# A change to a kernel

A Trainium2 kernel in raw Bass. Each change is traced through the code before it is run; then its result is given, and at the end why.

## The inputs

From the reference program:

~~~python
kernel_name = 'mk_decoder_preln_d1_seqx_r2_da12f2'
~~~

The reference program's inputs, by name, type and shape:

~~~text
x: float32 [8, 224, 512]
ctx_768: float32 [8, 750, 384]
L0_attn_w_qkv: float32 [2048, 512]
L0_attn_w_gated: float32 [1024, 512]
L0_attn_w_proj: float32 [512, 1024]
L0_attn_decay: float32 [8]
L0_xattn_Wq: float32 [512, 512]
L0_xattn_Wk: float32 [384, 512]
L0_xattn_Wv: float32 [384, 512]
L0_xattn_Wo: float32 [512, 512]
L0_xattn_bo: float32 [512]
L0_ffn_w1: float32 [2048, 512]
L0_ffn_b1: float32 [2048]
L0_ffn_w2: float32 [512, 2048]
L0_ffn_b2: float32 [512]
L0_ffn_gamma: float32 [512]
L0_ffn_beta: float32 [512]
~~~

## The kernel

This version passes the check below. Parts that the changes do not touch are left out, as marked.

~~~python
from contextlib import ExitStack
import numpy as np
import concourse.bass as bass
from concourse import mybir
F32 = mybir.dt.float32
F32R = mybir.dt.float32r
BF16 = mybir.dt.bfloat16
ALU = mybir.AluOpType
ACT = mybir.ActivationFunctionType
AX = mybir.AxisListType
NB, T, D = 8, 224, 512
TT = 112
H = 8
DK, DV = 64, 128
SC, DC = 750, 384
ST = 125
NST = SC // ST
KC = D // 128
CC = DC // 128
# ... lines 20 to 26 left out
NBIT = 8
# ... lines 28 to 37 left out
def build(nc, x, ctx_t, wa, wp, wb, w1, w2, decay, bo, b1, b2, gamma, beta, ident, xpos, bits, out):
    g_scr = nc.dram_tensor("g_scr", (NB, 128, H, T), F32, kind="Internal").ap()
    pw_scr = nc.dram_tensor("pw_scr", (H, T + TT), F32, kind="Internal").ap()
    x1_scr = nc.dram_tensor("x1_scr", (NB, T, D), F32, kind="Internal").ap()
    x2_scr = nc.dram_tensor("x2_scr", (NB, T, D), F32, kind="Internal").ap()
    x2_flat = x2_scr.rearrange("b t d -> (b t) d").rearrange("(n p) d -> n p d", p=128)
    out_flat = out.rearrange("b t d -> (b t) d").rearrange("(n p) d -> n p d", p=128)
    stack = ExitStack()
    with stack:
        def alloc(into, name, shape, dt):
            return into.enter_context(nc.sbuf_tensor(name, shape, dt))
        def sem(name):
            return stack.enter_context(nc.semaphore(name))
# ... lines 51 to 53 left out
        idn = alloc(stack, "idn", [128, 128], F32)
# ... lines 55 to 60 left out
        xb = alloc(pa, "xb", [TT, 2, D], F32)
# ... lines 62 to 68 left out
        tab = alloc(pa, "tab", [128, 4, KC, T], F32)
# ... lines 70 to 95 left out
        pw_bit = nrm_rows[0:1, 0:NBIT * H].rearrange("p (b h) -> p b h", b=NBIT)
        pw_dec = nrm_rows[0:1, 64:64 + NBIT * H].rearrange("p (b h) -> p b h", b=NBIT)
        pw_exp = nrm_rows[0:1, 128:128 + NBIT * H].rearrange("p (b h) -> p b h", b=NBIT)
# ... lines 99 to 103 left out
        wb_hi = alloc(pw, "wb_hi", [128, 14, 512], F32R)
        wb_lo = alloc(pw, "wb_lo", [128, 14, 512], F32R)
        w1_q = alloc(pw, "w1_q", [128, KC, HID], BF16)
        w2_q = alloc(pw, "w2_q", [128, HC, D], BF16)
        wq_inv = alloc(pw, "wq_inv", [128, 2], F32)
        w_mean = alloc(pw, "w_mean", [128, 2], F32)
        pa2 = ExitStack()
        w_raw = alloc(pa2, "w_raw", [128, 2, 2048], F32)
        wp_hi = alloc(pa2, "wp_hi", [128, H, 512], F32R)
        wp_lo = alloc(pa2, "wp_lo", [128, H, 512], F32R)
        g_in = alloc(pa2, "g_in", [128, 2, H, T], F32)
        g_hi = alloc(pa2, "g_hi", [128, 2, H, T], F32R)
        g_lo = alloc(pa2, "g_lo", [128, 2, H, T], F32R)
        xr = alloc(pa2, "xr", [TT, 2, D], F32)
        xo = alloc(pa2, "xo", [TT, 2, D], F32)
        w_t1 = alloc(pa2, "w_t1", [128, 2048], F32)
        ones = alloc(pa2, "ones", [128, 128], F32)
        pa2.close()
        pb = ExitStack()
        bo_b = alloc(pb, "bo_b", [TT, D], F32)
        xc = alloc(pb, "xc", [TT, 2, D], F32)
        xs = alloc(pb, "xs", [TT, 2, D], F32)
        xn2 = alloc(pb, "xn2", [TT, 2, D], F32)
        yt_hi = alloc(pb, "yt_hi", [128, KC, T], F32R)
        yt_lo = alloc(pb, "yt_lo", [128, KC, T], F32R)
        q_hi = alloc(pb, "q_hi", [128, KC, T], F32R)
        q_lo = alloc(pb, "q_lo", [128, KC, T], F32R)
        k_hi = alloc(pb, "k_hi", [128, KC, SC], F32R)
        k_lo = alloc(pb, "k_lo", [128, KC, SC], F32R)
        v_cat = alloc(pb, "v_cat", [ST, NST, 4, 4, DK], F32R)
        ctx_raw = alloc(pb, "ctx_raw", [128, CC, SC], F32)
        o_f = alloc(pb, "o_f", [128, KC, T], F32)
        o_tmp = alloc(pb, "o_tmp", [128, T], F32)
        r_b = alloc(pb, "r_b", [128, KC, T], F32)
        r_x = alloc(pb, "r_x", [TT, 2, H, DK], F32)
        small2 = alloc(pb, "small2", [TT, 128], F32)
        bl_st = small2[:, 0:12].rearrange("p (t n) -> p t n", t=2)
        bl_mv = small2[:, 12:16].rearrange("p (t n) -> p t n", t=2)
        bl_ve = small2[:, 16:18]
        bl_rs = small2[:, 18:20]
        negmax = small2[:, 32:48].rearrange("p (t h) -> p t h", t=2)
        rsum = small2[:, 48:64].rearrange("p (t h) -> p t h", t=2)
        rinv = small2[:, 64:80].rearrange("p (t h) -> p t h", t=2)
        pc = ExitStack()
        c_hi = alloc(pc, "c_hi", [128, CC, SC], F32R)
        c_lo = alloc(pc, "c_lo", [128, CC, SC], F32R)
        pc.close()
        prob = alloc(pb, "prob", [TT, 2, 2, SC], F32)
        pt_hi = alloc(pb, "pt_hi", [ST, 3, 2 * T], F32R)
        pt_lo = alloc(pb, "pt_lo", [ST, 3, 2 * T], F32R)
        pb.close()
        ph = ExitStack()
        gam_b = alloc(ph, "gam_b", [128, D], F32)
        bet_b = alloc(ph, "bet_b", [128, D], F32)
        b1_b = alloc(ph, "b1_b", [128, HID], F32)
        b2_b = alloc(ph, "b2_b", [128, D], F32)
        cx = alloc(ph, "cx", [128, 2, D], F32)
        cn = alloc(ph, "cn", [128, 2, D], F32)
        cr = alloc(ph, "cr", [128, 2, D], F32)
        xq = alloc(ph, "xq", [128, 2, D], BF16)
        xq_t = alloc(ph, "xq_t", [128, 2, KC, 128], BF16)
        h_f = alloc(ph, "h_f", [128, 2, HID], F32)
        h_g = alloc(ph, "h_g", [128, 2, HID], F32)
        hq = alloc(ph, "hq", [128, 2, HID], BF16)
        hq_t = alloc(ph, "hq_t", [128, 2, HC, 128], BF16)
        cout = alloc(ph, "cout", [128, 2, D], F32)
        idb = alloc(ph, "idb", [128, 128], BF16)
        magic = alloc(ph, "magic", [128, 1], F32)
# ... lines 172 to 177 stand in the diff
        wa_split_lo = sem("wa_split_lo")
        d_pow = sem("d_pow")
        d_step = sem("d_step")
        d_scr = sem("d_scr")
        d_in = sem("d_in")
        d_mat = sem("d_mat")
        held_dve = sem("held_dve")
        held_pool = sem("held_pool")
        init = sem("init")
        x_in = sem("x_in")
        ln_stats = sem("ln_stats")
        ln_var = sem("ln_var")
        ln_eps = sem("ln_eps")
        ln_rstd = sem("ln_rstd")
        xn_done = sem("xn_done")
        xt_full = sem("xt_full")
# ... lines 194 to 197 left out
        qk_shuf = sem("qk_shuf")
        qk_sin_done = sem("qk_sin_done")
# ... lines 200 to 231 left out
        wf_q = sem("wf_q")
# ... lines 233 to 239 left out
        x1_out = sem("x1_out")
        bo_in = sem("bo_in")
        b_x_in = sem("b_x_in")
# ... lines 243 to 254 left out
        c_in = sem("c_in")
        c_hi_done = sem("c_hi_done")
        c_lo_done = sem("c_lo_done")
# ... lines 258 to 281 left out
        x2_out = sem("x2_out")
        f_const = sem("f_const")
        f_bias = sem("f_bias")
        f_init = sem("f_init")
        f_in = [sem("f_in0"), sem("f_in1")]
# ... lines 287 to 289 left out
        f_rstd = sem("f_rstd")
        f_gam = sem("f_gam")
        f_xt_full = sem("f_xt_full")
        f_xt = sem("f_xt")
        f_h_full = sem("f_h_full")
        f_h = sem("f_h")
        f_gelu = sem("f_gelu")
        f_hs = sem("f_hs")
        f_round = sem("f_round")
        f_hq = sem("f_hq")
        f_ht_full = sem("f_ht_full")
        f_ht = sem("f_ht")
        f_y_full = sem("f_y_full")
        f_res = sem("f_res")
        f_y = sem("f_y")
# ... lines 305 to 311 stand in the diff
            return 2 * t + h // 4, slice((h % 4) * DV, (h % 4 + 1) * DV)
        w_pieces = [w.rearrange("(n p) m -> n (p m)", n=NB).rearrange("n (p m) -> n p m", p=128) for w in (w1, w2)]
# ... lines 314 to 325 stand in the diff
                    sp.dma_start(tab[:, :, :, :], xpos).then_inc(const_in, 16)
            sp.wait_ge(d_step, D_STEPS)
            sp.dma_start(pw_scr[:, 0:T], pw_rev).then_inc(d_scr, 16)
            sp.dma_start(pw_scr[:, T:T + TT], pw_zero).then_inc(d_scr, 16)
            sp.wait_ge(d_scr, 32)
            sp.dma_start(d_rev, bass.AP(tensor=pw_scr.tensor, offset=0, ap=[[1, TT], [T + TT, H], [1, T]])).then_inc(d_in, 16)
            def load_x(b):
                sp.wait_ge(xn_done, 2 * b)
                sp.wait_ge(xt_full, 2 * b)
                sp.dma_start(xb[:, :, :], x[b].rearrange("(t p) d -> p t d", p=TT)).then_inc(x_in, 16)
            def store_g(b):
                sp.wait_ge(g_done, G0 + 4 * b + 4)
                sp.dma_start(g_scr[b], g_f[:, :, :]).then_inc(g_out, 16)
            def load_w(b, k):
                sp.wait_ge(scan_sum, 2 * b + k + 1)
# ... lines 341 to 347 left out
            load_w(NB - 1, 1)
            sp.wait_ge(gate_full, 4 * NB)
            for n in range(2):
                sp.dma_start(w_raw[:, n, :].rearrange("p (c n) -> p c n", c=4),
                             wp[n * 512:(n + 1) * 512, :].rearrange("(c p) n -> p c n", p=128)).then_inc(wp_in[n], 16)
            sp.wait_ge(pv_done, 8 * NB)
            sp.wait_ge(s_mul, 8 * NB)
            sp.wait_ge(g_out, 16 * NB)
            for k in range(2):
                sp.dma_start(g_in[:, k, :, :], g_scr[k]).then_inc(g_back[k], 16)
            store_g(NB - 1)
        def a_pool():
            pool = nc.gpsimd
            pool.sem_inc(g_out, 16)
            pool.memset(mhalf[:, :], -0.5).then_inc(init, 1)
# ... lines 363 to 370 stand in the diff
                pool.tensor_scalar(ln_ve, ln_mv[:, :, 1], EPS, None, ALU.add).then_inc(ln_eps, 1)
                pool.wait_ge(ln_eps, b + 1)
                pool.tensor_tensor(ln_rs, ln_ve, mhalf[:TT, 0:2], ALU.pow).then_inc(ln_rstd, 1)
            def rot(b):
                for u in range(4):
                    pool.wait_ge(qk_raw_done, 4 * b + u + 1)
                    if u >= 2:
                        pool.wait_ge(qk_rot, 4 * b + u - 1)
                    table = tab[:, 2 * (u // 2), 2 * (u % 2):2 * (u % 2) + 2, :].rearrange("p c t -> p (c t)")
                    pool.tensor_tensor(qk_cos[:, u % 2, :], qk_raw[:, u % 2, :], table, ALU.mult).then_inc(qk_cos_done, 1)
            def gn(b, g):
                pool.wait_ge(gn_var, 16 * b + 8 * g + 8)
                pool.sem_inc(held_pool, 1)
                pool.tensor_scalar(gn_ve[:, g], gn_mv[:, g, :, :, 1], EPS, None, ALU.add).then_inc(gn_eps, 1)
                pool.wait_ge(gn_eps, 2 * b + g + 1)
                pool.tensor_tensor(gn_rs[:, g], gn_ve[:, g], mhalf[:TT, 0:8].rearrange("p (t h) -> p t h", t=2), ALU.pow).then_inc(gn_rstd, 1)
            def w_add(b, k):
                pool.wait_ge(scan_abs, 2 * b + k + 1)
# ... lines 389 to 394 stand in the diff
                ln(b + 1)
                w_add(b, 1)
                gn(b, 0)
                gn(b, 1)
                rot(b + 1)
            w_add(NB - 1, 0)
            w_add(NB - 1, 1)
            gn(NB - 1, 0)
            gn(NB - 1, 1)
        def a_act():
            act = nc.scalar
            def w_hi_part(n):
                act.wait_ge(wa_in[n % 2], 16 * (n // 2 + 1))
                act.activation(wa_hi[:, :, n, :], wa_raw[:, n % 2, :, :], ACT.Copy).then_inc(wa_split_hi, 1)
            def x_hi(b):
                for t in range(2):
# ... lines 411 to 451 left out
                    x_hi(b + 1)
                    qk_copy(b + 1, 0)
                normalise(b, 0)
                if more:
                    qk_copy(b + 1, 1)
                    qk_split(b + 1, 0)
                    qk_copy(b + 1, 2)
                normalise(b, 1)
                if more:
                    qk_copy(b + 1, 3)
                    qk_split(b + 1, 1)
                    qk_split(b + 1, 2)
                    qk_split(b + 1, 3)
            act.sem_inc(nrm_done, A_LN0)
            w_hi_part(0)
            x_hi(0)
            w_hi_part(1)
            qk_copy(0, 0)
            qk_copy(0, 1)
            qk_split(0, 0)
            qk_copy(0, 2)
            qk_split(0, 1)
            w_hi_part(2)
            qk_copy(0, 3)
            qk_split(0, 2)
            qk_split(0, 3)
            for n in range(3, 6):
                w_hi_part(n)
            act.wait_ge(wa_split_lo, 6)
            with act.Fori(0, NB - 1) as b:
                body(b, True)
            body(NB - 1, False)
        def a_dve():
            dve = nc.vector
            dve.sem_inc(g_done, G0)
            def ln_stats_part(b):
                dve.wait_ge(x_in, 16 * b + 16)
                for t in range(2):
                    dve.bn_stats(ln_st[:, t, :], xb[:, t, :]).then_inc(ln_stats, 1)
                for t in range(2):
                    dve.wait_ge(ln_stats, 2 * b + t + 1)
                    dve.sem_inc(held_dve, 1)
                    dve.bn_aggr(ln_mv[:, t, :], ln_st[:, t, :]).then_inc(ln_var, 1)
            def ln_scale_part(b):
                dve.wait_ge(ln_rstd, b + 1)
                for t in range(2):
                    dve.tensor_scalar(xb[:, t, :], xb[:, t, :], ln_mv[:, t, 0:1], ln_rs[:, t:t + 1], ALU.subtract, ALU.mult).then_inc(xn_done, 1)
            def w_lo_part(n):
                dve.wait_ge(wa_split_hi, n + 1)
                dve.tensor_tensor(wa_lo[:, :, n, :], wa_raw[:, n % 2, :, :], raw(wa_hi[:, :, n, :]), ALU.subtract).then_inc(wa_split_lo, 1)
# ... lines 502 to 507 left out
            def rot_step(b, u):
                if u >= 2:
                    w = u - 2
                    dve.wait_ge(qk_hi_done, 4 * b + w + 1)
                    out_ = qk_lo[:, w // 2, 2 * (w % 2):2 * (w % 2) + 2, :].rearrange("p c t -> p (c t)")
                    hi_ = qk_hi[:, w // 2, 2 * (w % 2):2 * (w % 2) + 2, :].rearrange("p c t -> p (c t)")
                    dve.tensor_tensor(out_, qk_sin[:, w % 2, :], raw(hi_), ALU.subtract).then_inc(qk_lo_done, 1)
                if u < 4:
                    dve.wait_ge(qk_raw_done, 4 * b + u + 1)
                    if u >= 2:
                        dve.wait_ge(qk_lo_done, 4 * b + u - 1)
                    dve.sem_inc(held_dve, 1)
                    dve.stream_shuffle(qk_sin[:, u % 2, :], qk_raw[:, u % 2, :], SWAP).then_inc(qk_shuf, 1)
                    dve.wait_ge(qk_shuf, 4 * b + u + 1)
                    table = tab[:, 2 * (u // 2) + 1, 2 * (u % 2):2 * (u % 2) + 2, :].rearrange("p c t -> p (c t)")
                    dve.tensor_tensor(qk_sin[:, u % 2, :], qk_sin[:, u % 2, :], table, ALU.mult).then_inc(qk_sin_done, 1)
                if 1 <= u < 5:
                    w = u - 1
                    dve.wait_ge(qk_sin_done, 4 * b + w + 1)
                    dve.wait_ge(qk_cos_done, 4 * b + w + 1)
                    dve.tensor_tensor(qk_sin[:, w % 2, :], qk_sin[:, w % 2, :], qk_cos[:, w % 2, :], ALU.add).then_inc(qk_rot, 1)
# ... lines 529 to 542 left out
            def body(b, more):
# ... lines 544 to 570 left out
                if more:
                    rot_step(b + 1, 0)
                head_shift(b, 1)
                if more:
                    rot_step(b + 1, 1)
                    rot_step(b + 1, 2)
                dve.wait_ge(g_out, 16 * b + 16)
                for u in range(4):
                    dve.wait_ge(t_full, 4 * b + u + 1)
                    dve.wait_ge(gate_done, 4 * b + u + 1)
                    dve.tensor_tensor(g_f[:, 2 * u:2 * u + 2, :].rearrange("p c t -> p (c t)"), P[:, RING[u], 0:2 * T],
                                      gate[:, 2 * u:2 * u + 2, :].rearrange("p c t -> p (c t)"), ALU.mult).then_inc(g_done, 1)
                if more:
                    for u in range(3, 6):
                        rot_step(b + 1, u)
            ln_stats_part(0)
            ln_scale_part(0)
            w_lo_part(0)
            x_lo(0)
            w_lo_part(1)
            for u in range(4):
                rot_step(0, u)
            w_lo_part(2)
            rot_step(0, 4)
            rot_step(0, 5)
            dve.memset(pw_row[:, :, 0:1], QK_SCALE).then_inc(d_step, 1)
            dve.wait_ge(d_pow, 1)
            for k in range(NBIT):
                have = 2 ** k
                more = min(have, T - have)
                dve.wait_ge(d_step, k + 1)
                dve.tensor_tensor(pw_row[:, :, have:have + more], pw_row[:, :, 0:more],
                                  pw_bit[:, k, :].rearrange("p (h n) -> p h n", n=1).broadcast_to([1, H, more]), ALU.mult).then_inc(d_step, 1)
            dve.wait_ge(d_step, NBIT + 1)
            dve.tensor_copy(pw_rev, pw_row[:, :, ::-1]).then_inc(d_step, 1)
            for n in range(3, 6):
                w_lo_part(n)
            dve.wait_ge(d_in, 16)
            dve.tensor_copy(dmat[:, :, :], d_rev[:, :, ::-1]).then_inc(d_mat, 1)
            dve.wait_ge(d_mat, 1)
            with dve.Fori(0, NB - 1) as b:
                body(b, True)
            body(NB - 1, False)
        def a_pe():
            pe = nc.tensor
            def x_transposes(b):
                for t in range(2):
                    pe.wait_ge(xn_done, 2 * b + t + 1)
                    if not isinstance(b, int):
                        pe.wait_ge(s_mul, 8 * b - 1 + t)
                    for c in range(KC):
                        m = pe.transpose(P[:, 4 + t, c * TT:(c + 1) * TT], xb[:, t, c * 128:(c + 1) * 128], idn[:TT, :TT])
                    m.then_inc(xt_full, 1)
            def qk_products(b):
                pe.wait_ge(xt_lo_done, 2 * b + 2)
                for u in range(4):
# ... lines 627 to 635 left out
            def body(b, more):
# ... lines 637 to 678 left out
                    mm3(pe, P[:TT, bank, cols], s_hi[:, h % 2, T:T + TT], s_lo[:, h % 2, T:T + TT], v_hi[:, 1, v], v_lo[:, 1, v],
                        False, True).then_inc(pv_done, 1)
                scores(0)
                scores(1)
                for h in range(H):
                    if h + 2 < H:
                        scores(h + 2)
                    outputs(h)
                if more:
                    x_transposes(b + 1)
                    qk_products(b + 1)
                for u in range(4):
                    pe.wait_ge(nrm_done, A_LN0 + 2 * b + 1 + u // 2)
                    if more:
                        pe.wait_ge(qk_raw_done, 4 * b + 5 + u)
                    for j in range(2):
# ... lines 695 to 701 stand in the diff
                body(b, True)
            body(NB - 1, False)
        WP_LOADS, WB_LOADS = 2, 4
        W_CUTS = [(0, 4), (4, 7), (7, 10), (10, 14)]
        F_PIECES = [(k, c) for k in range(2) for c in range(4)]
        W_USES = WP_LOADS + WB_LOADS + len(F_PIECES)
        def w_source(n):
            if n < WP_LOADS:
                return wp[n * 512:(n + 1) * 512, :].rearrange("(c p) n -> p c n", p=128), 4, 512
            if n < WP_LOADS + WB_LOADS:
                a, b = W_CUTS[n - WP_LOADS]
                return wb[a * 128:b * 128, :].rearrange("(c p) n -> p c n", p=128), b - a, 512
            k, c = F_PIECES[n - WP_LOADS - WB_LOADS]
            if k == 0:
                return w1[c * 128:(c + 1) * 128, :].rearrange("(c p) n -> p c n", p=128), 1, HID
# ... lines 717 to 721 left out
            if n < WP_LOADS:
                return (wp_hi if hi else wp_lo)[:, 4 * n:4 * n + 4, :]
            a, b = W_CUTS[n - WP_LOADS]
            return (wb_hi if hi else wb_lo)[:, a:b, :]
        N_SPLIT = WP_LOADS + WB_LOADS
        W_SPLIT_AT = ((2, 3), (4, 5), (), (), (), (), (), ())
        F_QUANT_AT = ((), (), (0,), (1,), (2,), (3, 4), (5, 6), (7,))
        X10 = 4
        def a2_sync():
            sp = nc.sync
            sp.wait_ge(t_full, 4 * NB)
            sp.wait_ge(g_out, 16 * NB + 16)
            sp.dma_start(xr[:, :, :], x[0].rearrange("(t p) d -> p t d", p=TT)).then_inc(xr_in, 16)
            def pair(j, last):
                for k in range(2):
                    if not last:
                        sp.wait_ge(gs_lo, 2 * j + k + 1)
                        sp.dma_start(g_in[:, k, :, :], g_scr[2 * j + k + 2]).then_inc(g_back[k], 16)
                    sp.wait_ge(x1_done, X10 + 4 * j + 2 * k + 2)
                    sp.dma_start(x1_scr[2 * j + k].rearrange("(t p) d -> p t d", p=TT), xo[:, :, :]).then_inc(x1_out, 16)
                    if not last or k == 0:
                        sp.dma_start(xr[:, :, :], x[2 * j + k + 1].rearrange("(t p) d -> p t d", p=TT)).then_inc(xr_in, 16)
            with sp.Fori(0, NB // 2 - 1) as j:
                pair(j, False)
            pair(NB // 2 - 1, True)
        def a2_pool():
            pool = nc.gpsimd
            pool.wait_ge(t_full, 4 * NB)
            pool.wait_ge(g_out, 16 * NB + 16)
            pool.memset(ones[:, :], 1.0).then_inc(ones_done, 1)
            for n in range(WP_LOADS, W_USES):
                pool.wait_ge(w_used[n % 2], n // 2)
                pool.dma_start(w_place(n), w_source(n)[0]).then_inc(w_in[n % 2], 16)
        def w_arrived(eng, n):
            if n < WP_LOADS:
                eng.wait_ge(wp_in[n], 16)
            else:
                eng.wait_ge(w_in[n % 2], 16 * (n // 2))
        def a2_act():
            act = nc.scalar
            def w_hi_part(n):
                w_arrived(act, n)
                act.activation(w_target(True, n), w_place(n), ACT.Copy).then_inc(w_hi_done, 1)
            act.wait_ge(pv_done, 8 * NB)
            for n in range(WP_LOADS):
                w_hi_part(n)
            act.wait_ge(t_full, 4 * NB)
            for b in range(NB):
# ... lines 770 to 773 left out
                for n in W_SPLIT_AT[b]:
                    w_hi_part(n)
        def a2_dve():
            dve = nc.vector
            dve.sem_inc(x1_done, X10)
            def w_lo_part(n):
                dve.wait_ge(w_hi_done, n + 1)
                dve.tensor_tensor(w_target(False, n), w_place(n), raw(w_target(True, n)), ALU.subtract).then_inc(w_used[n % 2], 1)
            def f_quant(m):
# ... lines 783 to 785 left out
                if m >= 1:
                    dve.wait_ge(wf_q, 3 * m)
                dve.tensor_scalar(w_t1[:, :], w_raw[:, n % 2, :], wq_inv[:, k:k + 1], -1.0, ALU.mult, ALU.max).then_inc(wf_q, 1)
                dve.wait_ge(wf_q, 3 * m + 1)
                dve.sem_inc(w_used[n % 2], 1)
                dve.tensor_scalar(w_t1[:, :], w_t1[:, :], 1.0, MAGIC, ALU.min, ALU.add).then_inc(wf_q, 1)
                dve.wait_ge(wf_q, 3 * m + 2)
                dst = w1_q[:, c, :] if k == 0 else w2_q[:, 4 * c:4 * c + 4, :].rearrange("p c n -> p (c n)")
                dve.tensor_scalar(dst, w_t1[:, :], MAGIC, None, ALU.subtract).then_inc(wf_q, 1)
            def f_scale():
                dve.wait_ge(wf_tot, 1)
                dve.tensor_scalar(w_mean[:, :], P[:, 4, 0:2], 1.0 / (D * HID), EPS, ALU.mult, ALU.max).then_inc(wf_scale, 1)
# ... lines 798 to 800 left out
            for n in range(WP_LOADS):
                w_lo_part(n)
            for b in range(NB):
# ... lines 804 to 807 left out
                for n in W_SPLIT_AT[b]:
                    w_lo_part(n)
# ... lines 810 to 814 left out
        def residual_a2(b):
            dve = nc.vector
            dve.wait_ge(xr_in, 16 * b + 16)
            if b >= 1:
                dve.wait_ge(x1_out, 16 * b)
# ... lines 820 to 836 left out
                        for c in range(H):
                            m = mm3(pe, P[:TT, 2 * k + t, :], g_hi[:, k, c, tile], g_lo[:, k, c, tile], wp_hi[:, c, :], wp_lo[:, c, :],
                                    c == 0, c == H - 1)
                        m.then_inc(y_full, 1)
            with pe.Fori(0, NB // 2 - 1) as j:
                pair(j)
            pair(NB // 2 - 1)
        X20 = 2
        NT = 3 * H
        K_WIDE = (376, 374)
        K_HALF = (slice(0, 376), slice(376, SC))
        KV_BANK = (6, 7, 4, 5)
        on_hi, on_lo = k_hi[:, :, 0:T], k_lo[:, :, 0:T]
        def score_row(t):
            return P[:TT, 2 * t:2 * t + 2, :].rearrange("p b n -> p (b n)")[:, 0:SC]
        def b_sync():
            sp = nc.sync
            sp.wait_ge(y_full, 2 * NB)
            sp.wait_ge(wf_q, 24)
            sp.wait_ge(x1_out, 16 * NB)
            sp.dma_start(bo_b[:, :], bo.rearrange("(a n) -> a n", a=1).broadcast_to([TT, D])).then_inc(bo_in, 16)
            sp.dma_start(xc[:, :, :], x1_scr[0].rearrange("(t p) d -> p t d", p=TT)).then_inc(b_x_in, 16)
            sp.dma_start(ctx_raw[:, :, :], ctx_t[0].rearrange("(c p) s -> p c s", p=128)).then_inc(c_in, 16)
            with sp.Fori(0, NB - 1) as b:
                sp.wait_ge(c_lo_done, 3 * b + 3)
                sp.dma_start(ctx_raw[:, :, :], ctx_t[b + 1].rearrange("(c p) s -> p c s", p=128)).then_inc(c_in, 16)
                sp.wait_ge(b_xbias, 2 * b + 2)
                sp.dma_start(xc[:, :, :], x1_scr[b + 1].rearrange("(t p) d -> p t d", p=TT)).then_inc(b_x_in, 16)
                b_store(b)
            b_store(NB - 1)
        def b_store(b):
            sp = nc.sync
            sp.wait_ge(x2_done, X20 + 2 * b + 2)
            sp.dma_start(x2_scr[b].rearrange("(t p) d -> p t d", p=TT), xs[:, :, :]).then_inc(x2_out, 16)
        def b_pool():
            pool = nc.gpsimd
            pool.sem_inc(x2_out, 16)
            def ln(b):
                pool.wait_ge(b_var, 2 * b + 2)
                pool.sem_inc(held_pool, 1)
                pool.tensor_scalar(bl_ve, bl_mv[:, :, 1], EPS, None, ALU.add).then_inc(b_eps, 1)
                pool.wait_ge(b_eps, b + 1)
                pool.tensor_tensor(bl_rs, bl_ve, mhalf[:TT, 0:2], ALU.pow).then_inc(b_rstd, 1)
            def residual(b):
                pool.wait_ge(x2_out, 16 * b + 16)
                for t in range(2):
                    pool.wait_ge(b_xn, 2 * b + t + 1)
                    pool.tensor_tensor(xs[:, t, :], xc[:, t, :], bo_b[:, :], ALU.add).then_inc(b_xbias, 1)
# ... lines 885 to 889 left out
        def b_act():
# ... lines 891 to 901 left out
            def c_hi_part(b, c):
                act.activation(c_hi[:, c, :], ctx_raw[:, c, :], ACT.Copy).then_inc(c_hi_done, 1)
            def body(b, prefetch):
# ... lines 905 to 922 left out
                def o_half(h):
                    act.wait_ge(o_full, NT * b + 3 * h + 3)
                    here, there = slice((h % 2) * DK, (h % 2 + 1) * DK), slice((1 - h % 2) * DK, (2 - h % 2) * DK)
                    act.activation(o_tmp[here, :], P[there, 7, (h % 2) * T:(h % 2 + 1) * T], ACT.Copy).then_inc(o_tmp_done, 1)
# ... lines 927 to 943 left out
                if prefetch:
                    x_hi(b + 1)
                    act.wait_ge(c_in, 16 * b + 32)
# ... lines 947 to 956 left out
            act.wait_ge(c_in, 16)
# ... lines 958 to 963 left out
        def b_dve():
            dve = nc.vector
            def ln_stats_part(b):
                dve.wait_ge(b_x_in, 16 * b + 16)
                for t in range(2):
                    dve.bn_stats(bl_st[:, t, :], xc[:, t, :]).then_inc(b_stats, 1)
# ... lines 970 to 973 left out
            def ln_scale_part(b):
                dve.wait_ge(b_rstd, b + 1)
                for t in range(2):
                    dve.tensor_scalar(xn2[:, t, :], xc[:, t, :], bl_mv[:, t, 0:1], bl_rs[:, t:t + 1], ALU.subtract, ALU.mult).then_inc(b_xn, 1)
# ... lines 978 to 988 left out
            def c_lo_part(b, c):
                dve.wait_ge(c_hi_done, CC * b + c + 1)
                dve.tensor_tensor(c_lo[:, c, :], ctx_raw[:, c, :], raw(c_hi[:, c, :]), ALU.subtract).then_inc(c_lo_done, 1)
            def body(b, prefetch):
# ... lines 993 to 1028 left out
                dve.tensor_copy(r_x[:, :, :, :].rearrange("p t h d -> p (t h) d"),
                                small2[:, 64:80].rearrange("p (n d) -> p n d", d=1).broadcast_to([TT, 2 * H, DK])).then_inc(r_exp, 1)
# ... lines 1031 to 1051 left out
            dve.wait_ge(bo_in, 16)
# ... lines 1053 to 1061 left out
        def b_pe():
            pe = nc.tensor
            WQ, WK, WV, WO = 0, 4, 7, 10
            def x_transposes(b):
                for t in range(2):
                    pe.wait_ge(b_xn, 2 * b + t + 1)
                    for c in range(KC):
                        m = pe.transpose(P[:, 2 + t, c * TT:(c + 1) * TT], xn2[:, t, c * 128:(c + 1) * 128], idn[:TT, :TT])
# ... lines 1070 to 1079 left out
            def body(b, prefetch):
                for u in range(8):
# ... lines 1082 to 1086 left out
                    for c in range(CC):
                        if u == 0:
                            pe.wait_ge(c_lo_done, CC * b + c + 1)
# ... lines 1090 to 1111 left out
                def transposes(h):
                    for t in range(2):
                        pe.wait_ge(exp_done, 2 * H * b + 2 * h + t + 1)
                        for g in range(3):
# ... lines 1116 to 1119 left out
                            for s in (2 * g, 2 * g + 1):
                                m = pe.transpose(P[:ST, 4 + g, (s % 2) * T + t * TT:(s % 2) * T + (t + 1) * TT],
                                                 prob[:, h % 2, t, s * ST:(s + 1) * ST], idn[:TT, :TT])
# ... lines 1123 to 1146 left out
                for t in range(2):
                    for c in range(KC):
                        m = pe.transpose(P[:, t, c * TT:(c + 1) * TT], r_x[:, t, 2 * c:2 * c + 2, :].rearrange("p h d -> p (h d)"),
                                         idn[:TT, :TT])
# ... lines 1151 to 1157 left out
                for t in range(2):
                    tile = slice(t * TT, (t + 1) * TT)
                    for c in range(KC):
                        m = mm3(pe, P[:TT, t, :], on_hi[:, c, tile], on_lo[:, c, tile], wb_hi[:, WO + c, :], wb_lo[:, WO + c, :],
                                c == 0, c == KC - 1)
                    m.then_inc(z_full, 1)
            pe.wait_ge(x1_done, X10 + 2 * NB)
            x_transposes(0)
            q_products(0)
            with pe.Fori(0, NB - 1) as b:
                body(b, True)
            body(NB - 1, False)
        NV = 13
        NH = 9
        def c_sync():
            sp = nc.sync
            sp.wait_ge(x2_out, 16 * NB + 16)
            sp.wait_ge(z_full, 2 * NB)
            sp.wait_ge(b_xbias, 2 * NB)
            for t in range(2):
                sp.dma_start(cx[:, t, :], x2_flat[t]).then_inc(f_in[t], 16)
            for dst, src, there in ((gam_b, gamma, f_const), (bet_b, beta, f_const), (b1_b, b1, f_bias), (b2_b, b2, f_bias)):
                sp.dma_start(dst[:, :], src.rearrange("(a n) -> a n", a=1).broadcast_to([128, src.shape[0]])).then_inc(there, 16)
            def load(j, k):
                t = 2 * j + k
                sp.wait_ge(f_res, t - 1)
                sp.dma_start(cx[:, k, :], x2_flat[t]).then_inc(f_in[k], 16)
            def store(j, k):
                t = 2 * j + k
                sp.wait_ge(f_y, t + 1)
                sp.dma_start(out_flat[t], cout[:, k, :]).then_inc(f_out[k], 16)
            load(1, 0)
            load(1, 1)
            with sp.Fori(0, FT // 2 - 2) as j:
                for k in range(2):
                    store(j, k)
                    load(j + 2, k)
            for j in (FT // 2 - 2, FT // 2 - 1):
                for k in range(2):
                    store(j, k)
            for k in range(2):
                sp.wait_ge(f_out[k], 16 * (FT // 2) + 16)
        def c_pool():
            pool = nc.gpsimd
            pool.wait_ge(x2_out, 16 * NB + 16)
            pool.wait_ge(z_full, 2 * NB)
            pool.sem_inc(f_out[0], 16)
            pool.sem_inc(f_out[1], 16)
            pool.memset(magic[:, :], MAGIC).then_inc(f_init, 1)
            pool.tensor_copy(idb[:, :], idn[:, :]).then_inc(f_init, 1)
            pool.wait_ge(f_const, 32)
            def scale(j, k):
                t = 2 * j + k
                for n in range(2):
                    pool.wait_ge(f_var, 2 * t + n + 1)
                    pool.sem_inc(held_pool, 1)
                    pool.tensor_scalar(cs[:, k, 16 + n:17 + n], cs[:, k, 13 + 2 * n:14 + 2 * n], EPS, None, ALU.add).then_inc(f_eps, 1)
                    pool.wait_ge(f_eps, 2 * t + n + 1)
                    pool.tensor_tensor(cs[:, k, 18 + n:19 + n], cs[:, k, 16 + n:17 + n], mhalf[:, 0:1], ALU.pow).then_inc(f_rstd, 1)
            def affine(j, k):
                t = 2 * j + k
                pool.wait_ge(f_vec, NV * t + 6)
                pool.tensor_tensor(cn[:, k, :], cn[:, k, :], gam_b[:, :], ALU.mult).then_inc(f_gam, 1)
                pool.wait_ge(f_gam, 2 * t + 1)
                pool.tensor_tensor(cn[:, k, :], cn[:, k, :], bet_b[:, :], ALU.add).then_inc(f_gam, 1)
            def residual(j, k):
                pool.wait_ge(f_out[k], 16 * j + 16)
                pool.tensor_tensor(cout[:, k, :], cx[:, k, :], b2_b[:, :], ALU.add).then_inc(f_res, 1)
# ... lines 1226 to 1231 left out
            pool.wait_ge(f_bias, 32)
# ... lines 1233 to 1275 left out
        def c_dve():
            dve = nc.vector
            def normal(j, k, part):
                t = 2 * j + k
                v, base = cs[:, k, :], NV * t
                if part == 0:
                    dve.wait_ge(f_in[k], 16 * j + 16)
                    dve.bn_stats(v[:, 0:6], cx[:, k, :]).then_inc(f_vec, 1)
# ... lines 1284 to 1288 left out
                elif part == 1:
                    dve.wait_ge(f_rstd, 2 * t + 1)
                    dve.tensor_scalar(cn[:, k, :], cx[:, k, :], v[:, 12:13], v[:, 18:19], ALU.subtract, ALU.mult).then_inc(f_vec, 1)
# ... lines 1292 to 1315 left out
            def piece(j, k, q):
                t = 2 * j + k
                cols = slice(q * 512, (q + 1) * 512)
                dve.wait_ge(f_h_full, 4 * t + q + 1)
                dve.scalar_tensor_tensor(h_f[:, k, cols], P[:, q, :], cs[:, k, 24:25], b1_b[:, cols], ALU.mult, ALU.add).then_inc(f_h, 1)
            def output(j, k):
                t = 2 * j + k
                dve.wait_ge(f_y_full, t + 1)
                dve.wait_ge(f_res, t + 1)
                dve.wait_ge(f_hs, NH * t + 9)
                dve.scalar_tensor_tensor(cout[:, k, :], P[:, 7, :], cs[:, k, 41:42], cout[:, k, :], ALU.mult, ALU.add).then_inc(f_y, 1)
            def step(j, k, before=True, one_more=True, two_more=True):
                t = 2 * j + k
                v, base = cs[:, k, :], NH * t
                for q in range(4):
# ... lines 1331 to 1341 stand in the diff
                dve.tensor_scalar(v[:, 37:38], v[:, 36:37], EPS, None, ALU.max).then_inc(f_hs, 1)
                dve.wait_ge(f_hs, base + 6)
                dve.reciprocal(v[:, 38:39], v[:, 37:38]).then_inc(f_hs, 1)
                dve.wait_ge(f_hs, base + 7)
                dve.tensor_scalar(v[:, 40:41], v[:, 38:39], 127.0, None, ALU.mult).then_inc(f_hs, 1)
                dve.tensor_scalar(v[:, 41:42], v[:, 37:38], 1.0 / 127.0, w_mean[:, 1:2], ALU.mult, ALU.mult).then_inc(f_hs, 1)
                if two_more:
                    normal(j + 1, k, 0)
                    normal(j + 1, k, 1)
                for n in range(2):
                    cols = slice(n * 1024, (n + 1) * 1024)
                    dve.wait_ge(f_round, 2 * t + n + 1)
                    dve.tensor_scalar(hq[:, k, cols], h_f[:, k, cols], MAGIC, 127.0, ALU.subtract, ALU.min).then_inc(f_hq, 1)
                if two_more:
                    normal(j + 1, k, 2)
            for part in range(4):
# ... lines 1358 to 1360 left out
            dve.wait_ge(f_bias, 32)
            step(0, 0, before=False)
# ... lines 1363 to 1368 left out
            output(FT // 2 - 1, 1)
# ... lines 1370 to 1445 left out
def xpos_tables():
    f = np.float32
    scale_vec = (np.arange(0, D, 2, dtype=f) + f(0.4 * D)) / f(1.4 * D)
    pos = np.arange(T, dtype=f)
    scale = scale_vec.astype(np.float64)[None, :] ** (pos[:, None] / f(512.0)).astype(np.float64)
    half = D // 2
    inv_freq = (1.0 / 10000.0 ** (np.arange(half, dtype=np.float64) / half)).astype(f)
    angle = (pos[:, None] * inv_freq[None, :]).astype(np.float64)
    sign = np.where(np.arange(D) % 2 == 0, -1.0, 1.0)
# ... lines 1455 to 1460 left out
def kernel(x, ctx_768, L0_attn_w_qkv, L0_attn_w_gated, L0_attn_w_proj, L0_attn_decay, L0_xattn_Wq, L0_xattn_Wk,
# ... lines 1462 to 1465 left out
    bits = np.repeat(2.0 ** np.arange(NBIT), H).reshape(1, NBIT, H).astype(np.float32)
    arrays = {
        "x": x, "ctx_t": np.asarray(ctx_768).transpose(0, 2, 1),
        "wa": wa.reshape(D, 6, 512), "wp": np.asarray(L0_attn_w_proj).T,
        "wb": np.concatenate([L0_xattn_Wq, L0_xattn_Wk, L0_xattn_Wv, L0_xattn_Wo], axis=0),
        "w1": np.asarray(L0_ffn_w1).T, "w2": np.asarray(L0_ffn_w2).T,
        "decay": L0_attn_decay, "bo": L0_xattn_bo, "b1": L0_ffn_b1, "b2": L0_ffn_b2,
        "gamma": L0_ffn_gamma, "beta": L0_ffn_beta,
        "ident": np.eye(128, dtype=np.float32), "xpos": xpos_tables(), "bits": bits,
# ... lines 1475 to 1477 left out
    for name, a in arrays.items():
        a = np.ascontiguousarray(a)
        data[f"in_{name}"] = a
        args.append(nc.dram_tensor(f"in_{name}", a.shape, mybir.dt.from_np(a.dtype), kind="ExternalInput").ap())
    out = nc.dram_tensor("out", (NB, T, D), F32, kind="ExternalOutput").ap()
    build(nc, *args, out)
    return run_bass_kernel_spmd(nc, [data], core_ids=[0]).results[0]["out"]
~~~

## The check

Each version is built for the chip and then run in the instruction-level simulator with its race detector on. The run must end, and the outputs must be finite and agree with the reference within bounds. A version can fail by a data race, a semaphore race, a deadlock, NaN or inf, wrong values, a read of memory that it has not written, or a refusal by the build. The simulator fills memory that was never written with NaN and refuses most reads of bytes that still belong to an earlier tile. The race detector takes semaphore waits and drains, with what follows from them, as order. Queue order serves between TensorE's matmuls and transposes, except in the row-tile case below; on another engine it does not order a compute instruction's write after an earlier compute instruction's read, whatever the distance. It also counts as data races, when nothing orders them, two engines on one PSUM bank and 32-partition quadrant, reads included; two matmuls from different row tiles of one tiling mode into one bank and quadrant; and two Pool instructions in which different Q7 cores both read or both write the same 16 partitions, the cores being counted from each operand's start partition. A wait on an engine's compute instruction covers its earlier compute instructions. Most reads of SBUF or PSUM bytes last written under another tensor's name are refused, padding included.

## Change 1, to the kernel above

~~~diff
--- before.py
+++ after.py
@@ -172,6 +172,7 @@
         cs = alloc(ph, "cs", [128, 2, 64], F32)
         ph.close()
         pw.close()
+        ident_in = sem("ident_in")
         const_in = sem("const_in")
         wa_in = [sem("wa_in0"), sem("wa_in1")]
         wa_split_hi = sem("wa_split_hi")
@@ -305,7 +306,7 @@
         f_out = [sem("f_out0"), sem("f_out1")]
         RING = (6, 7, 4, 5)
         A_LN0 = 1
-        CONSTS = 16 * (3 + NBIT)
+        CONSTS = 16 * (2 + NBIT)
         D_STEPS = NBIT + 2
         G0 = 4
         def head_bank(t, h):
@@ -314,12 +315,12 @@
         def a_sync():
             sp = nc.sync
             sp.dma_start(xb[:, :, :], x[0].rearrange("(t p) d -> p t d", p=TT)).then_inc(x_in, 16)
-            sp.dma_start(idn[:, :], ident).then_inc(const_in, 16)
+            sp.dma_start(idn[:, :], ident).then_inc(ident_in, 16)
             for n in range(6):
                 if n >= 2:
                     sp.wait_ge(wa_split_lo, n - 1)
                 sp.dma_start(wa_raw[:, n % 2, :, :], wa[:, n, :].rearrange("(c p) n -> p c n", p=128)).then_inc(wa_in[n % 2], 16)
-                if n == 0:
+                if n == 1:
                     sp.dma_start(pw_exp, bits).then_inc(const_in, 16)
                     for k in range(NBIT):
                         sp.dma_start(pw_dec[:, k, :], decay.rearrange("(a h) -> a h", a=1)).then_inc(const_in, 16)
@@ -363,8 +364,9 @@
             pool.wait_ge(init, 1)
             pool.memset(pw_zero, 0.0).then_inc(init, 1)
             pool.memset(w_acc[:, :], 0.0).then_inc(scan_sum, 1)
-            pool.wait_ge(const_in, CONSTS)
-            pool.tensor_tensor(pw_bit, pw_dec, pw_exp, ALU.pow).then_inc(d_pow, 1)
+            def decay_powers():
+                pool.wait_ge(const_in, CONSTS)
+                pool.tensor_tensor(pw_bit, pw_dec, pw_exp, ALU.pow).then_inc(d_pow, 1)
             def ln(b):
                 pool.wait_ge(ln_var, 2 * b + 2)
                 pool.sem_inc(held_pool, 1)
@@ -389,6 +391,7 @@
                 pool.wait_ge(scan_sum, 2 * b + k + 1)
                 pool.tensor_tensor(w_acc[:, k:k + 1], w_acc[:, k:k + 1], w_part[:, k:k + 1], ALU.add).then_inc(scan_sum, 1)
             ln(0)
+            decay_powers()
             rot(0)
             with pool.Fori(0, NB - 1) as b:
                 w_add(b, 0)
@@ -695,7 +698,7 @@
                         for t in range(2):
                             m = pe.transpose(P[:, RING[u], j * T + t * TT:j * T + (t + 1) * TT], nrm[:, t, 2 * u + j, :], idn[:TT, :TT])
                     m.then_inc(t_full, 1)
-            pe.wait_ge(const_in, CONSTS)
+            pe.wait_ge(ident_in, 16)
             x_transposes(0)
             qk_products(0)
             with pe.Fori(0, NB - 1) as b:
@@ -1331,11 +1334,11 @@
                     piece(j, k, q)
                 if one_more:
                     normal(j + k, 1 - k, 3)
-                if before:
-                    output(j - 1 + k, 1 - k)
                 for q in range(4):
                     dve.wait_ge(f_gelu, 4 * t + q + 1)
                     dve.tensor_reduce(v[:, 32 + q:33 + q], h_g[:, k, q * 512:(q + 1) * 512], AX.X, ALU.max, apply_absolute_value=True).then_inc(f_hs, 1)
+                if before:
+                    output(j - 1 + k, 1 - k)
                 dve.wait_ge(f_hs, base + 4)
                 dve.tensor_reduce(v[:, 36:37], v[:, 32:36], AX.X, ALU.max).then_inc(f_hs, 1)
                 dve.wait_ge(f_hs, base + 5)
~~~

### Trace

1. Hunks in order.
   - A new semaphore `ident_in`.
   - `CONSTS` goes from 16*(3+8)=176 to 16*(2+8)=160.
   - The `idn` load now increments `ident_in`, and the block loading `pw_exp`, `pw_dec` and `tab` moves from after weight load n=0 to after n=1.
   - In Pool, the `const_in` wait and the `pw_bit` power move into `decay_powers()`, called between `ln(0)` and `rot(0)`.
   - TensorE waits `ident_in` 16 instead of `const_in` CONSTS.
   - In the last phase, `output(j - 1 + k, 1 - k)` moves below the four absolute-max reductions (`f_hs`, `h_g`, `cs`, bank 7, `cout`).

2. The counts. `const_in` now receives one increment of 16 from `bits`, eight from `pw_dec` and one from `tab`: 16*10 = 160, equal to CONSTS. The wait is for the full total, so no partial DMA completion can satisfy it. `ident_in` has one DMA, 16, and the wait is 16. Both counts agree.

3. The moved load block. At n=1 the guard `if n >= 2` is not taken, so the sync queue reaches the block without waiting. Could the later waits form a cycle? Load n=5 needs `wa_split_lo` 4, which is `w_lo_part(3)`, which DVE issues after the decay ladder. The ladder needs `d_pow` 1, from `decay_powers()`, which needs `const_in` 160, all of it issued at n=1. Only after the n loop does sync wait `d_step` 10, and DVE reaches that count without any later weight load. `d_in` is waited after `w_lo_part(5)`, and load 5 precedes the `d_scr` stores in the queue. No cycle appears here.

4. Pool order. `ln(0)` needs `ln_var` 2 from DVE, whose first work waits only `x_in` 16. Then `decay_powers()` waits 160 and writes `pw_bit`; then `rot(0)` reads `tab` for the cosine products. Pool's reads of `pw_dec`, `pw_exp` and `tab` therefore all follow `const_in` 160. `mhalf` is written earlier on Pool, with `pool.wait_ge(init, 1)` standing before `ln`. This hunk closes for Pool's own reads.

5. The readers of `idn`. The first is `x_transposes(0)`, after `pe.wait_ge(ident_in, 16)`. Later TensorE readers follow on the same queue. The Pool reader `pool.tensor_copy(idb[:, :], idn[:, :])` comes after `pool.wait_ge(z_full, 2 * NB)`, which TensorE increments long after its `ident_in` wait. All printed readers are covered.

6. The wait removed from TensorE also covered other data: `tab`. Who reads `tab` besides Pool? DVE, in `rot_step`: `table = tab[:, 2 * (u // 2) + 1, ...]`, then `dve.tensor_tensor(qk_sin[:, u % 2, :], qk_sin[:, u % 2, :], table, ALU.mult)`. What orders that after the DMA `sp.dma_start(tab[:, :, :, :], xpos)`?
   - For (b,u)=(0,0), the waits ahead of it are `qk_raw_done` 1 and `qk_shuf` 1. `qk_shuf` is DVE's own. `qk_raw_done` belongs to the raw q/k copies after the TensorE products.
   - Before the change, the chain was `const_in` 176, TensorE `x_transposes(0)`, `qk_products(0)`, `qk_raw_done`, DVE. That chain carried the `tab` DMA.
   - After it, TensorE starts from `ident_in` 16, and the chain carries only the identity.

7. Does DVE inherit `const_in` 160 in another way before `rot_step(0, 0)`? Its printed prologue is `ln_stats_part(0)` (`x_in` 16), `ln_scale_part(0)` (`ln_rstd` 1), `w_lo_part(0)`, `x_lo(0)`, `w_lo_part(1)`.
   - `ln_rstd` 1 comes from Pool's `ln(0)`, which now runs before the `const_in` wait. Under the old order it would have carried it; this second path is removed too.
   - `w_lo_part` waits `wa_split_hi`, and ScalarE's `w_hi_part` waits `wa_in`. Those semaphores count the weight DMAs only. Even `wa_in[1]` at 16, for load n=1, is issued before `tab`.
   - The first indirect cover is `dve.wait_ge(qk_cos_done, 4 * b + w + 1)`, since Pool's cosine follows its own 160 wait. In `rot_step(0, 1)` this stands below the u=1 sine product, so the u=0 and u=1 reads of table 1 both precede it. From u=2 on the reads are covered: `rot_step(0, 2)` comes after DVE passed that wait.
   - `d_pow` is waited only after `rot_step(0, 5)`.
   - `x_lo` and ScalarE's `qk_copy` are left out; nothing printed there names `const_in`.

8. Could DMA queue order help? The Trainium skill's DMA page says completion is not FIFO per issuing engine and that only the full completion count shows data landed. So neither sync queue order nor the landed weight loads 0 and 1, which are issued before `tab`, order it for these two reads. `tab` holds 4*4*224*4 = 14336 bytes per partition, about 1.8 MB, now queued behind a second weight load, which makes it later. Whether the bytes are there in time is a matter of timing. If late, the product would read unwritten memory; if early, the values are right but the pair DMA write and DVE read is still unordered.

9. The `output` move. `output` for the previous tile t-1 waits `f_hs` 9*(t-1)+9 = base, already reached by DVE's own nine increments. The four new reductions ahead of it raise `f_hs` to base+4, and `base + 4` is still waited afterwards. DVE's queue is FIFO, so these later increments do not stand in for earlier ones. The columns differ: `cs[:, k, 32:36]` against `cs[:, 1 - k, 41:42]`. For t=1, base = 9; for the last tile 13, base = 117.

10. Can the reductions block `output`? They need `f_gelu` 4t+4, and the four pieces feeding gelu have been issued already above. The first `step(0, 0, before=False)` has no output. The ScalarE and TensorE order in that phase is left out, so a wait on `f_y` ahead of gelu cannot be excluded, but no printed line shows one.

11. Weighing. The counts, the identity readers and the load loop close. The DVE reads of `tab` at (0,0) and (0,1) have lost both paths from `const_in`, through TensorE and through `ln_rstd`, on every schedule. An early arrival in the simulator does not create an order, so the race detector is expected to report the `tab` DMA against DVE's sine product. A read of unwritten memory is possible only if the DMA is late, so it ranks below. The forecast is a data race.

Verdict before the run: it fails with a data race (chance of passing: 6 in 100).

### Result

The version failed with a data race.

~~~text
RaceCondition: Single-core race (core 0)
READ(tab) without proper synchronization with prior op WRITE(tab) that updates const_in to 160, but this READ only waited on const_in >= 0. The prior op is SDMA packets on HWDGE queue of SP (qSPDynamicHW) engines 0,1,2,3,4,5,6,7,8,9,10,11,12,13,14,15 (#13 on engine 0).
Prior Instruction I-65 :  SP DMACopy out=[dt.float32@tab_set:[[3584, 128], [1, 3584]]] in=[dt.float32@in_xpos_set:[[3584, 128], [1, 3584]]] queue=qSPDynamicHW mode=Copy oob_is_err=True cce_op=AluOpType.bypass single_packet=False ant_dge_precooked=True  update:S[const_in]+=16
Current Instruction I-1534 : DVE TensorTensor wait:S[qk_shuf]>=1 out=[dt.float32@qk_sin_set:[[896, 128], [1, 448]]] in=[dt.float32@qk_sin_set:[[896, 128], [1, 448]], dt.float32@tab_set+896:[[3584, 128], [1, 448]]] op=AluOpType.mult  update:S[qk_sin_done]++1
~~~

## Trying a fix

Steps 6 and 7 found this. The prior WRITE(tab) raises const_in to 160; the DVE multiply, reading tab+896, waited only on qk_shuf>=1, hence const_in >= 0. DVE needs its own full wait before its prologue rotations, which covers both exposed reads and later ones.

~~~diff
--- before.py
+++ after.py
@@ -592,4 +592,5 @@
             x_lo(0)
             w_lo_part(1)
+            dve.wait_ge(const_in, CONSTS)
             for u in range(4):
                 rot_step(0, u)
~~~

DVE then reads tab only after all ten const_in increments, so both exposed products are ordered. The sync queue issues these loads after weight load 1 without waiting on DVE, so no printed cycle arises. The moved output remains the main risk: its f_hs wait follows four uncounted increments, but those come from the same engine after the counted ones. The left-out ScalarE and TensorE order of the last phase could still hide a block. A pass is likely. Chance of passing: 89 in 100.

The patched version passed the check.

The pass confirms the ordering of `tab`; the patched version was not run on a chip. The wait cures the fault and also holds the first shuffle until these loads have landed, though `stream_shuffle` reads no `tab`; directly before the sine product would also do. The multiply itself carries only the wait on `qk_shuf`, but DVE also passes `dve.wait_ge(qk_raw_done, 4 * b + u + 1)` before it; neither wait carries `const_in`. A wait of DVE's own is not strictly needed: an order inherited through another wait would also do. No run tested the `output` move alone.

## Why change 1 failed

The deciding rule comes from the race detector: a read of loaded bytes needs an order after the load, such as its full completion count, waited on by the reader or inherited through another wait. Before the change these lines inherited it, among other ways, through TensorE's products and through Pool's `ln(0)`. A chip could multiply by table bytes that have not landed; whether timing would expose that is not run.

The trace in hindsight. Steps 6 and 7 decided it, and both hold: the narrowed TensorE wait had also covered `tab`, and `ln_rstd` had stopped carrying the count. The arithmetic holds as well: 16*(2+8) = 160 and 4*4*224*4 = 14336 bytes. The message names only u=0; that u=1 was equally bare rests on the printed order.

Step 7 left open the bodies of `x_lo` and `qk_copy`; the message settles that they supply no order for this read. Step 10 left open a block around `output`. The patched version keeps that move and passed, so no such block occurs in it.

To carry over. When a wait on a shared load semaphore is narrowed or moved on one engine, list every buffer that semaphore covered and every engine that inherited the order through that wait. Then check that each such reader is still ordered after its own buffer's load before its first read, such as by that load's full count, on whichever semaphore, by its own wait or an inherited one.
